# A change to a kernel

A Trainium2 kernel in raw Bass. Each change is traced through the code before it is run; then its result is given, and at the end why.

## The inputs

From the reference program:

~~~python
kernel_name = 'mk_vit_tower_cls_d1_tok_img1024_r4_1972a4'
~~~

The reference program's inputs, by name, type and shape:

~~~text
x: float32 [32, 64, 256, 4]
cls_tok: float32 [1, 1, 256]
L0_tok_Wq_w: float32 [64, 64]
L0_tok_Wq_b: float32 [64]
L0_tok_Wk_w: float32 [64, 64]
L0_tok_Wk_b: float32 [64]
L0_tok_Wv_w: float32 [64, 64]
L0_tok_Wv_b: float32 [64]
L0_tok_w_bias: float32 [256, 256]
L0_tok_out_w: float32 [256, 256]
L0_tok_out_b: float32 [256]
L0_tok_ln_g: float32 [256]
L0_tok_ln_b: float32 [256]
L0_tok_local_mask: bool [256, 256]
L0_attn_Wq: float32 [256, 256]
L0_attn_Wkv: float32 [256, 1280]
L0_attn_Wout: float32 [1024, 256]
L0_ffn_g1: float32 [256]
L0_ffn_Wq: float32 [256, 256]
L0_ffn_Wdkv: float32 [256, 128]
L0_ffn_Wuk: float32 [128, 256]
L0_ffn_Wuv: float32 [128, 256]
L0_ffn_Wo: float32 [256, 256]
L0_ffn_g2: float32 [256]
L0_ffn_gate_w: float32 [256, 8]
L0_ffn_w1: float32 [8, 256, 512]
L0_ffn_w2: float32 [8, 512, 256]
~~~

## The kernel

This version passes the check below. Parts that the changes do not touch are left out, as marked.

~~~python
from contextlib import ExitStack
import numpy as np
import concourse.bass as bass
from concourse import mybir
class Names:
    pass
F32 = mybir.dt.float32
F32R = mybir.dt.float32r
BF16 = mybir.dt.bfloat16
U8 = mybir.dt.uint8
I32 = mybir.dt.int32
U32 = mybir.dt.uint32
# ... lines 13 to 15 left out
P = 128
F, L, H = 64, 256, 4
MODEL = F * H
KT = MODEL // P
LT = L // P
SEQ = L + 1
HEADS, DK, DV = 16, 16, 64
PAIRS = HEADS // 2
# ... lines 24 to 26 left out
NEXP, HID = 8, 512
MT = HID // P
TOKT, TOKW = 5, 128
CHUNK = 66 * P
# ... lines 31 to 33 left out
CROWS = 80
# ... lines 35 to 37 left out
def sbuf(nc, ctx, name, shape, dt=F32):
    return ctx.enter_context(nc.sbuf_tensor(name, shape, dt))
# ... lines 40 to 42 left out
def sems(nc, ctx, *names):
    held = [nc.alloc_semaphore(n) for n in names]
    ctx.callback(release, nc, held)
    return held
def power(pool, out, x, exponent):
    e = exponent[0:out.shape[0], :]
    while len(e.shape) < len(out.shape):
        e = e.unsqueeze(len(e.shape))
    return pool.tensor_tensor(out, x, e.to_broadcast(list(out.shape)), ALU.pow)
def load_constants(nc, v, a):
# ... lines 53 to 58 stand in the diff
        brow = sbuf(nc, ctx, "brow", [P, 768])
        bpart = sbuf(nc, ctx, "bpart", [P, 3, 768], BF16)
        brest = sbuf(nc, ctx, "brest", [P, 2, 768])
# ... lines 62 to 72 left out
        one = sbuf(nc, ctx, "c_one", [1, P])
# ... lines 74 to 78 left out
        mask80 = sbuf(nc, ctx, "mask80", [CROWS, HEADS, DV])
        vb = sbuf(nc, ctx, "c_vb", [CROWS, 1024])
        onesel = sbuf(nc, ctx, "c_onesel", [P, 4])
        ps = ctx.enter_context(nc.psum_tensor("ps0", [P, 8, 512], F32))
        (zeroed, tables, ld_bd, ld_w, ld_mask, ld_bias, ld_cls, all_rows, mask_f, wb_ready, wbT, bias_split,
         cls_stats, cls_norm, cls_T, cls_Tc, cls_proj, cls_sq, cls_ss, cls_rn, cls_unit, cls_vb, cls_mul, cls_sum,
         cls_pair, cls_step, cls_v, identr, cls_lift, cls_rstd, powers, wv_high, ew_done) = sems(
# ... lines 86 to 91 left out
        def _(sp):
# ... lines 93 to 103 left out
            for n, b in enumerate((a.bk, a.bk, a.bv, a.bv, a.bk, a.bk, a.bv, a.bv)):
                sp.dma_start(brow[:, n * F:(n + 1) * F], b.partition_broadcast(P)).then_inc(ld_bias, 16)
            sp.dma_start(brow[:, 512:768], a.out_b.partition_broadcast(P)).then_inc(ld_bias, 16)
            for hh in range(2):
                sp.dma_start(bq[hh * F:(hh + 1) * F, :], a.bq).then_inc(ld_bias, 16)
            sp.wait_ge(zeroed, 8)
            for hh in range(2):
                rows = slice(hh * F, (hh + 1) * F)
                sp.dma_start(v.wkv_bd[rows, hh * F:(hh + 1) * F], a.wkT).then_inc(ld_bd, 16)
                sp.dma_start(v.wkv_bd[rows, P + hh * F:P + (hh + 1) * F], a.wvT).then_inc(ld_bd, 16)
                sp.dma_start(v.wq_bd[rows, hh * F:(hh + 1) * F], a.wqT).then_inc(ld_bd, 16)
            sp.wait_ge(ld_bd, 96)
            for dst, src in ((v.g_ln, a.ln_g), (v.b_ln, a.ln_b), (v.g1, a.g1)):
                sp.dma_start(dst[:], src.partition_broadcast(P)).then_inc(ld_w, 16)
            sp.dma_start(v.cls32[:], a.cls_tok.partition_broadcast(32)).then_inc(ld_w, 16)
            sp.dma_start(v.outw[:], a.out_w.rearrange("(k p) n -> p k n", p=P)).then_inc(ld_w, 16)
            wout_heads = a.wout.rearrange("(c g h e d) n -> c h e d g n", c=2, g=2, h=2, e=2)
            for c in range(2):
                for e in range(2):
# ... lines 123 to 133 stand in the diff
            pool.memset(v.root[:], 0.5).then_inc(powers, 1)
            pool.memset(v.ident[:], 0.0).then_inc(zeroed, 1)
            pool.memset(v.wkv_bd[:], 0.0).then_inc(zeroed, 1)
# ... lines 137 to 150 left out
            pool.memset(mask80[:], 0.0).then_inc(zeroed, 1)
            pool.wait_ge(zeroed, 17)
            pool.affine_select(out=v.ident[:], in_=v.ident[:], compare_op=ALU.not_equal, fill=1.0, base=0,
                               pattern=[[-1, P]], channel_multiplier=1).then_inc(tables, 1)
            pool.wait_ge(tables, 1)
            pool.sem_inc(tables, 2)
            pool.wait_ge(tables, 3)
            pool.affine_select(out=v.causal_q[:], in_=v.causal_q[:], compare_op=ALU.is_ge, fill=MASKED, base=0,
                               pattern=[[0, 2], [-1, P]], channel_multiplier=1).then_inc(tables, 1)
            pool.affine_select(out=v.causal_k[:], in_=v.causal_k[:], compare_op=ALU.is_ge, fill=MASKED, base=1,
                               pattern=[[-1, 2], [1, P + 1]], channel_multiplier=-1).then_inc(tables, 1)
            pool.affine_select(out=onesel[:], in_=onesel[:], compare_op=ALU.not_equal, fill=1.0, base=-DK,
                               pattern=[[-32, 4]], channel_multiplier=1).then_inc(tables, 1)
            pool.affine_select(out=v.blk4[:], in_=v.blk4[:], compare_op=ALU.is_ge, fill=0.0, base=0,
                               pattern=[[-32, 4]], channel_multiplier=1).then_inc(tables, 1)
            pool.wait_ge(tables, 7)
            pool.affine_select(out=v.blk4[:], in_=v.blk4[:], compare_op=ALU.is_ge, fill=0.0, base=31,
                               pattern=[[32, 4]], channel_multiplier=-1).then_inc(tables, 1)
            pool.wait_ge(tables, 8)
            for r in range(3):
                pool.affine_select(out=mask80[:], in_=mask80[:], compare_op=ALU.not_equal, fill=1.0, base=-32 * r,
                                   pattern=[[-1, HEADS], [0, DV]], channel_multiplier=1).then_inc(tables, 1)
                pool.wait_ge(tables, 9 + r)
# ... lines 174 to 180 stand in the diff
            pool.tensor_copy(v.ident_bf[:], v.ident[:]).then_inc(identr, 1)
            pool.wait_ge(powers, 2)
# ... lines 183 to 211 left out
        def _(dve):
# ... lines 213 to 246 left out
            dve.tensor_reduce(ss[:, 0:32], sq[:, 0:512].rearrange("p (g d) -> p g d", d=DK), AX.X,
                              ALU.add).then_inc(cls_ss, 1)
            dve.tensor_reduce(ss[:, 32:48], sq[:, 512:1536].rearrange("p (g d) -> p g d", d=DV), AX.X,
# ... lines 250 to 261 stand in the diff
                              rn[:, 0:32].unsqueeze(2).to_broadcast([1, 32, DK]), ALU.mult).then_inc(cls_unit, 1)
            dve.tensor_tensor(vn[:].rearrange("p (g d) -> p g d", d=DV),
                              ps[0:1, 4:6, :].rearrange("p a (g d) -> p (a g) d", d=DV),
                              rn[:, 32:48].unsqueeze(2).to_broadcast([1, 16, DV]), ALU.mult).then_inc(cls_unit, 1)
            dve.wait_ge(all_rows, 1)
            dve.wait_ge(zeroed, 17)
            dve.wait_ge(tables, 14)
# ... lines 269 to 275 left out
            dve.tensor_tensor(vb[:], ps[0:CROWS, 0:2, :].rearrange("p a n -> p (a n)"),
                              mask80[:].rearrange("p h d -> p (h d)"), ALU.mult).then_inc(cls_vb, 1)
            dve.wait_ge(cls_mul, 6)
            dve.tensor_reduce(sums[:], qkw[:].rearrange("p w (h d) -> p w h d", d=DK), AX.X, ALU.add).then_inc(cls_sum, 1)
# ... lines 280 to 295 left out
            dve.tensor_tensor(pcm[:], pc[0:CROWS, 1], mask80[:, :, 0], ALU.mult).then_inc(cls_step, 1)
# ... lines 297 to 306 left out
        def _(pe):
            pe.wait_ge(tables, 1)
# ... lines 309 to 332 left out
def mixer_and_attention(nc, v, a, nb):
    with ExitStack() as ctx:
# ... lines 335 to 350 left out
        qh = sbuf(nc, ctx, "qh", [P, KT, L], F32R)
        ql = sbuf(nc, ctx, "ql", [P, KT, L], F32R)
# ... lines 353 to 359 stand in the diff
        qm = sbuf(nc, ctx, "qm", [P, LT, HEADS])
        rq = sbuf(nc, ctx, "rq", [P, 2, LT, HEADS])
        km = sbuf(nc, ctx, "km", [P, LT, HEADS])
        rk = sbuf(nc, ctx, "rk", [P, LT, HEADS])
        prl = sbuf(nc, ctx, "prl", [CROWS, L])
        psq = sbuf(nc, ctx, "psq", [CROWS, L])
        racl = sbuf(nc, ctx, "racl", [P, LT, HEADS])
        acl = sbuf(nc, ctx, "acl", [P, 2, LT, HEADS])
        Vr = sbuf(nc, ctx, "Vr", [P, LT, HEADS * DV])
        vsq = sbuf(nc, ctx, "vsq", [P, 2, 512])
        vss = sbuf(nc, ctx, "vss", [P, LT, HEADS])
        vsm = sbuf(nc, ctx, "vsm", [P, LT, HEADS])
        vrn = sbuf(nc, ctx, "vrn", [P, LT, HEADS])
        vc = sbuf(nc, ctx, "vc", [P, LT, HEADS])
        V = sbuf(nc, ctx, "V", [P, 2, LT, HEADS * DV])
        R = sbuf(nc, ctx, "R", [P, 2, 2, LT, L])
        PR = sbuf(nc, ctx, "PR", [P, 2, 2, LT, QCOLS])
        oTs = sbuf(nc, ctx, "oTs", [P, 2, PAIRS, QCOLS])
        osq = sbuf(nc, ctx, "osq", [P, PAIRS, L])
        osums = sbuf(nc, ctx, "osums", [P, L])
        ssb = sbuf(nc, ctx, "ssb", [P, 2, LT, HEADS])
        oss = sbuf(nc, ctx, "oss", [P, 2, LT, HEADS])
        osm = sbuf(nc, ctx, "osm", [P, LT, HEADS])
        orr = sbuf(nc, ctx, "orr", [P, LT, HEADS])
        onm = sbuf(nc, ctx, "onm", [P, LT, HEADS])
        orn = sbuf(nc, ctx, "orn", [P, LT, HEADS])
# ... lines 386 to 392 stand in the diff
        (x_loaded, x2_ready, q_done, kv_done, eq_done, ek_done, ev_done, den_done, den_t, den_r, num_done, y_done,
         hpre_done, ln_stats, ln_rooted, ln_done, h1_done, ln2_stats, ln2_rooted, xn_done, xn_T, xT_done, xh_done,
         xl_done) = sems(
            nc, ctx, "x_loaded", "x2_ready", "q_done", "kv_done", "eq_done", "ek_done", "ev_done", "den_done", "den_t",
            "den_r", "num_done", "y_done", "hpre_done", "ln_stats", "ln_rooted", "ln_done", "h1_done", "ln2_stats",
            "ln2_rooted", "xn_done", "xn_T", "xT_done", "xh_done", "xl_done")
        (kT_done, k_sq, cls_done, prl_done, racl_done, k_lift, k_inv, v_done, v_sq, v_ss, v_lift, v_rn, v_c,
         v_ready, p_sq, p_hi, p_ready, acl_done, qT_done, q_sq, qn_done, q_lift, q_inv) = sems(
            nc, ctx, "kT_done", "k_sq", "cls_done", "prl_done", "racl_done", "k_lift", "k_inv", "v_done",
            "v_sq", "v_ss", "v_lift", "v_rn", "v_c", "v_ready", "p_sq", "p_hi", "p_ready", "acl_done", "qT_done",
# ... lines 403 to 410 stand in the diff
            "sc_spread", "oT_done", "out_done", "h2_done", "h2_stored", "h1_kept", "pool_step")
        block = ctx.enter_context(nc.Block())
        x_flat = a.x.rearrange("n c l h -> n c (l h)")
        BQ, BK0, BK1, BDEN, BNUM, BPRE = 5, 6, 7, 5, 4, 6
        BXT, BKT, BQT, BCLS, BSC, BOUT = 6, 5, 7, 6, 7, 4
        VPIECES = ((0, 0, 4), (0, 1, 5), (1, 0, 7), (1, 1, 4))
# ... lines 417 to 429 left out
        def _(sp):
            def load_x(j):
                src = x_flat[bass.ds(j, 1)].rearrange("n c m -> c (n m)")
                sp.dma_start(xraw[0:F, 4:4 + L * H], src).then_inc(x_loaded, 16)
                sp.dma_start(xraw[F:P, 3:3 + L * H], src).then_inc(x_loaded, 16)
# ... lines 435 to 437 left out
            def keep_parts(tiles, rows, out):
                for n, part in enumerate(tiles):
# ... lines 440 to 451 stand in the diff
                    keep_parts((kh, kl), v.kparts, k_out)
# ... lines 453 to 465 stand in the diff
            sp.wait_ge(x2_ready, 2)
            load_x(2)
# ... lines 468 to 473 left out
            with sp.Fori(1, nb - 3) as i:
                done, at, now = sp.snap(i - 1), sp.snap(i + 3), sp.snap(i + 1)
# ... lines 476 to 478 left out
                load_x(at)
# ... lines 480 to 492 left out
        def _(pool):
# ... lines 494 to 534 left out
            def sample(i, d, before, more):
# ... lines 536 to 540 left out
                if more:
                    value_roots(i + 1, 0)
                    value_scale(i + 1, 0)
# ... lines 544 to 549 stand in the diff
        def _(act):
            def mixer(j):
                act.wait_ge(q_done, j + 1)
                act.activation(eq[:], ps[:, BQ, :].rearrange("p (a n) -> p a n", a=2), ACT.Exp, bias=v.nbq[:],
                               scale=-1.0).then_inc(eq_done, 1)
                for t in range(LT):
                    act.wait_ge(kv_done, LT * j + t + 1)
# ... lines 557 to 562 left out
            def keys(j):
                act.wait_ge(kT_done, j + 1)
                need(act, moved1, 128 * j)
                act.activation(kh[:], ps[:, BKT, :].rearrange("p (c n) -> p c n", c=KT), ACT.Copy)
                act.activation(ksq[:], ps[:, BKT, :].rearrange("p (c n) -> p c n", c=KT), ACT.Square).then_inc(k_sq, 1)
            def class_sims(j):
                act.wait_ge(cls_done, j + 1)
                act.activation(prl[:], ps[0:CROWS, BCLS, 0:L], ACT.Relu).then_inc(prl_done, 1)
                act.activation(racl[:], ps[:, BCLS, CLS:CLS + 32].rearrange("p (t g) -> p t g", t=LT),
                               ACT.Relu).then_inc(racl_done, 1)
            def values(j, n):
                t, half, bank = VPIECES[n]
                act.wait_ge(v_done, 4 * j + n + 1)
                act.activation(Vr[:, t, half * 512:(half + 1) * 512], ps[:, bank, :], ACT.Copy)
                if n >= 2 or not isinstance(j, int) or j > 0:
                    act.wait_ge(v_ss, 4 * j + n - 1)
                act.activation(vsq[:, n % 2], ps[:, bank, :], ACT.Square).then_inc(v_sq, 1)
            def queries(j):
                act.wait_ge(qT_done, j + 1)
                act.activation(qh[:], ps[:, BQT, :].rearrange("p (c n) -> p c n", c=KT), ACT.Copy)
                act.activation(qsq[:], ps[:, BQT, :].rearrange("p (c n) -> p c n", c=KT), ACT.Square).then_inc(q_sq, 1)
# ... lines 584 to 591 stand in the diff
                act.activation(osq[:, p], ps[:, 2 + p % 2, 0:L], ACT.Square).then_inc(o_sq, 1)
            def sums_out(i, b):
                act.wait_ge(o_sums, 2 * i + b + 1)
                act.activation(osums[:], ps[:, SBANK[b], 0:L], ACT.Copy).then_inc(sums_copied, 1)
# ... lines 596 to 652 left out
        def _(dve):
# ... lines 654 to 707 left out
            def key_norms(j):
                dve.wait_ge(kn_done, j + 1)
# ... lines 710 to 717 left out
            def key_lows(j):
                dve.wait_ge(k_sq, j + 1)
                dve.tensor_tensor(kl[:], ps[:, BKT, :].rearrange("p (c n) -> p c n", c=KT), kh[:].bitcast(F32),
                                  ALU.subtract).then_inc(kl_done, 1)
            def query_lows(j):
                dve.wait_ge(q_sq, j + 1)
                dve.tensor_tensor(ql[:], ps[:, BQT, :].rearrange("p (c n) -> p c n", c=KT), qh[:].bitcast(F32),
                                  ALU.subtract).then_inc(ql_done, 1)
# ... lines 726 to 733 left out
            def value_rows(j, e, t):
                dve.wait_ge(v_c, 2 * j + t + 1)
                dve.tensor_tensor(V[:, e, t].rearrange("p (g d) -> p g d", d=DV),
                                  Vr[:, t].rearrange("p (g d) -> p g d", d=DV),
                                  vc[:, t].unsqueeze(2).to_broadcast([P, HEADS, DV]), ALU.mult).then_inc(v_ready, 1)
# ... lines 739 to 744 left out
            def prob(i, d, p):
                dve.wait_ge(relu_done, PAIRS * i + p + 1)
# ... lines 747 to 750 left out
                dve.tensor_tensor(PR[:, p % 2, :, :, 0:L], R[:, p % 2], R[:, p % 2], ALU.mult).then_inc(prob_done, 1)
# ... lines 752 to 755 left out
            def output_norms(i, d):
# ... lines 757 to 763 left out
                dve.wait_ge(o_copied, PAIRS * i + PAIRS)
# ... lines 765 to 771 left out
            def output_scale_turned(i):
                dve.wait_ge(o_scale, 3 * i + 1)
                dve.wait_ge(o_tanh, i + 1)
# ... lines 775 to 781 stand in the diff
                dve.tensor_tensor(scs[32:48], turned[32:48], scs[32:48].bitcast(F32), ALU.subtract).then_inc(sc_split, 1)
            def scale_outputs(i, d, m):
                dve.wait_ge(sc_spread, PAIRS * i + 2 * m + 2)
# ... lines 785 to 898 left out
        def _(pe):
# ... lines 900 to 906 left out
            def mixer_keys(j, t):
                pe.matmul(ps[:, BK0 + t, :], v.ones_bf[0:96, :], v.biasr[0:96, 0:512], start=True, stop=False,
                          skip_group_check=True)
# ... lines 910 to 912 left out
                last.then_inc(kv_done, 1)
# ... lines 914 to 962 left out
            def project_values(j, n):
                t, half, bank = VPIECES[n]
# ... lines 965 to 967 left out
                elif n == 1:
                    pe.wait_ge(kl_done, j + 1)
                elif n == 2:
                    pe.wait_ge(ql_done, j + 1)
# ... lines 972 to 990 left out
            def key_sums(j):
                pe.wait_ge(k_sq, j + 1)
                norm_sums(ksq, KN).then_inc(kn_done, 1)
            def class_products(j):
                pe.wait_ge(k_lift, j + 1)
                for k in range(KT):
                    pe.matmul(ps[0:CROWS, BCLS, 0:L], v.wkc[:, k, :], xT[:, k, :], start=k == 0, stop=k == KT - 1,
                              skip_group_check=True)
                for t in range(LT):
                    for k in range(KT):
                        last = pe.matmul(ps[:, BCLS, CLS + 16 * t:CLS + 16 * t + 16], xT[:, k, t * P:(t + 1) * P],
                                         v.wqc[:, k, :], start=k == 0, stop=k == KT - 1, skip_group_check=True)
                last.then_inc(cls_done, 1)
            def query_sums(j):
                pe.wait_ge(q_sq, j + 1)
                pe.wait_ge(racl_done, j + 1)
# ... lines 1007 to 1021 stand in the diff
                    pe.wait_ge(p_ready, i + 1)
                    pe.wait_ge(v_ready, 2 * i + 2)
                need(pe, o_sq, PAIRS * i + p - 1)
                pe.wait_ge(prob_done, PAIRS * i + p + 1)
                pe.matmul(ps[:, 2 + p % 2, 0:QCOLS], v.vcls3[:, p * P:(p + 1) * P], v.pcl[:, d, :], start=True,
                          stop=False, skip_group_check=True)
                for t in range(LT):
                    for hh in range(2):
                        n = 2 * p + hh
                        last = pe.matmul(ps[64 * hh:64 * hh + 64, 2 + p % 2, 0:QCOLS], V[:, d, t, n * DV:(n + 1) * DV],
                                         PR[:, p % 2, hh, t, :], start=False, stop=True, skip_group_check=True)
                last.then_inc(av_done, 1)
            def head_sums(i, b):
                pe.wait_ge(o_sq, PAIRS * i + 4 * b + 4)
# ... lines 1036 to 1040 left out
                last.then_inc(o_sums, 1)
            def turn_sums(i, b):
                pe.wait_ge(sums_copied, 2 * i + b + 1)
                for t in range(LT):
                    last = pe.matmul(ps[:, SBANK[b], SUMS + 8 * t:SUMS + 8 * t + 8], osums[:, t * P:(t + 1) * P], v.sel8[:],
                                     start=True, stop=True, skip_group_check=True)
                last.then_inc(o_ss, 1)
            def turn_scale(i, more):
# ... lines 1049 to 1051 left out
                for t in range(LT):
                    last = pe.transpose(ps[:, BSC, t * P:(t + 1) * P], osc[:, t, :], v.ident[:])
                last.then_inc(sc_turned, 1)
            def spread_scale(i, m, more):
                if m == 0:
                    pe.wait_ge(sc_split, i + 1)
                    if more:
                        pe.wait_ge(den_t, i + 3)
                elif m >= 2:
# ... lines 1061 to 1067 stand in the diff
                for p in (2 * m, 2 * m + 1):
                    for t in range(LT):
                        last = pe.matmul(ps[:, BOUT, t * MODEL:(t + 1) * MODEL], OT[:, m % 2, p % 2, t * P:(t + 1) * P],
                                         v.wout[:, p, :], start=p == 0 and t == 0, stop=p == PAIRS - 1,
                                         skip_group_check=True)
# ... lines 1073 to 1171 left out
def class_tokens(nc, v, a, nb):
    NP = PAIRS * nb
    NT = NP // P
    with ExitStack() as ctx:
# ... lines 1176 to 1183 left out
        on = sbuf(nc, ctx, "b_on", [P, PAIRS, nb])
# ... lines 1185 to 1192 left out
        cT = v.ccls
# ... lines 1194 to 1198 left out
        ps = ctx.enter_context(nc.psum_tensor("psB", [P, 8, 512], F32))
        (squared, norms_sum, norms, tanhed, scaled, unit, attn_out, h2_done, stat, y_done, ysq_done, rms, hn_done,
         hn_T, hT_done, c_done, cT_done, kv_done, v_copied, k_copied, vT_done, v_turned, spread, sc_turned,
         o_done, x_done, stored, lifted, rooted, x_clear, tables, ld_gate) = sems(
# ... lines 1203 to 1210 left out
        def _(sp):
# ... lines 1212 to 1214 left out
            rows = a.bs[0:nb * SEQ].rearrange("(n s) d -> n s d", s=SEQ)[:, 0, :]
            sp.dma_start(rows, base[:]).then_inc(stored, 16)
# ... lines 1217 to 1219 left out
        def _(pool):
# ... lines 1221 to 1230 left out
            pool.iota(token_no[:, 0], pattern=[[0, LT]], base=0, channel_multiplier=SEQ).then_inc(tables, 1)
            pool.iota(token_no[:, 1:], pattern=[[SEQ, nb], [P, LT]], base=1, channel_multiplier=1).then_inc(tables, 1)
            pool.memset(v.lower[:], 1.0).then_inc(tables, 1)
            pool.memset(v.earlier[:], 1.0).then_inc(tables, 1)
            pool.wait_ge(tables, 4)
# ... lines 1236 to 1248 left out
        def _(dve):
# ... lines 1250 to 1256 left out
            dve.tensor_copy(scx[:], sc[:].unsqueeze(3).to_broadcast([P, NT, 2, P // 2])).then_inc(spread, 1)
# ... lines 1258 to 1279 left out
            dve.tensor_copy(cT[:], ps[:, 3, 0:nb]).then_inc(cT_done, 1)
            dve.wait_ge(kv_done, 1)
# ... lines 1282 to 1292 left out
        def _(pe):
            pe.wait_ge(squared, 1)
            for c in range(NT):
                last = pe.matmul(ps[:, 0, 2 * c:2 * c + 2], sq[:, c * P:(c + 1) * P], v.half2[:, 0:2], start=True, stop=True,
                                 skip_group_check=True)
# ... lines 1298 to 1303 left out
            for pr in range(PAIRS):
                last = pe.matmul(ps[0:nb, 1, 0:MODEL], on[:, pr, :], v.wout[:, pr, :], start=pr == 0,
                                 stop=pr == PAIRS - 1)
# ... lines 1307 to 1314 left out
            last.then_inc(c_done, 1)
            pe.wait_ge(cT_done, 1)
# ... lines 1317 to 1323 stand in the diff
            last.then_inc(vT_done, 1)
            pe.wait_ge(v_turned, 1)
# ... lines 1326 to 1328 left out
def latent_attention(nc, v, a, nb):
    with ExitStack() as ctx:
# ... lines 1331 to 1343 left out
        cT = sbuf(nc, ctx, "m_cT", [P, SEQ])
# ... lines 1345 to 1356 left out
        on = sbuf(nc, ctx, "m_on", [P, LT, MODEL])
# ... lines 1358 to 1374 left out
        both = sbuf(nc, ctx, "r_both", [P, LT, NEXP], BF16)
# ... lines 1376 to 1384 left out
        ps = ctx.enter_context(nc.psum_tensor("psC", [P, 8, 512], F32))
        (pad_done, preset, h2_loaded, vl_done, stored, ln_stats, rooted, y_done, kept, hn_done, hn_T, hT_done, lat_done,
         cT_done, k_done, k_copied, v_done, v_copied, q_done, q_copied, kcls_done, pool_step) = sems(
# ... lines 1388 to 1390 left out
        (s_done, max_done, nm_done, qx_done, t_done, kb_done, exp_done, vc_ready, pv_done, o_copied, back_done, rec_done,
         on_done, on_turned, oT_done, wo_done, x_done, base_done) = sems(
# ... lines 1393 to 1395 left out
        (x_sq, rms, r_rooted, z_done, z_copied, z_turned, zT_done, lg_done, lg_read, rank_step, ranked, chosen, eb_done,
         ex_done, counted, placed, slot_step, gate_step, slots, rows_out, odd_clear) = sems(
# ... lines 1398 to 1401 left out
        BA, BB, OB = 6, 7, 4
# ... lines 1403 to 1420 left out
        def _(sp):
# ... lines 1422 to 1429 left out
            def sample(i, d, before, behind):
                at = (i, i + 1, i + 2, i - 1, 2 * i + 2, 16 * i + 32, 16 * i)
                if not isinstance(i, int):
                    at = [sp.snap(n) for n in at]
# ... lines 1434 to 1454 left out
        def _(pool):
# ... lines 1456 to 1474 left out
            def scatter(i, d):
                first = isinstance(i, int) and i == 2
                rows = slice(0, nb if first else P)
# ... lines 1478 to 1480 left out
                for t in range(1 if first else LT):
                    for s in range(2):
                        if not first or n:
                            pool.wait_ge(rows_out, 16 * n if first else sent(i - 3) + 16 * n)
                        pool.sem_inc(pool_step, 1)
                        pool.indirect_dma_start(
                            v.xg, bass.IndirectOffsetOnAxis(ap=idx[rows, d, s, t:t + 1], axis=0),
                            tn[rows, d, s, t], None).then_inc(rows_out, 16)
# ... lines 1489 to 1512 left out
            pool.memset(V[:, :, :, :, DK:DK + 1], 1.0).then_inc(preset, 1)
# ... lines 1514 to 1526 left out
        def _(act):
# ... lines 1528 to 1530 left out
            def copy_latent(j):
                act.wait_ge(lat_done, j + 1)
                act.activation(cT[:, 1:SEQ], ps[:, BA, 0:L], ACT.Copy).then_inc(cT_done, 1)
# ... lines 1534 to 1546 left out
            def copy_output(i, g):
                act.wait_ge(pv_done, 4 * i + g + 1)
                act.activation(oa[:, g % 2, :], ps[:, OB + g % 2, 0:L], ACT.Copy).then_inc(o_copied, 1)
# ... lines 1550 to 1623 left out
        def _(dve):
# ... lines 1625 to 1651 left out
            def class_keys(j, d):
                dve.tensor_copy(kT[:, d, :, 0], v.kclsT[:, :, bass.ds(j, 1)].rearrange("p a b -> p (a b)")).then_inc(kcls_done, 1)
                need(dve, k_done, 2 * j)
                dve.tensor_copy(cT[:, 0:1], v.ccls[:, bass.ds(j, 1)]).then_inc(kcls_done, 1)
            def last_key(j, d):
                dve.wait_ge(k_copied, 2 * j + 2)
                dve.tensor_tensor(kb[:, d], kT[:, d, :, L:SEQ].to_broadcast([P, GROUPS, 4]),
                                  v.blk4[:].unsqueeze(1).to_broadcast([P, GROUPS, 4]), ALU.mult).then_inc(kb_done, 1)
# ... lines 1660 to 1674 left out
            def lower_queries(i, d, g):
                dve.wait_ge(nm_done, 4 * i + g + 1)
                dve.tensor_tensor(qx[:, g % 2], ps[:, OB + g % 2, L:2 * L], qT[:, d, g], ALU.add).then_inc(qx_done, 1)
            def divide(i, g):
                bank = (BB, BA, BB, BB)[g]
                dve.wait_ge(back_done, 4 * i + g + 1)
                out = ps[:, bank, 0:L].rearrange("p (t h r) -> p t h r", t=LT, h=4)
                dve.reciprocal(rec[:, g % 2], out[:, :, :, DK]).then_inc(rec_done, 1)
# ... lines 1683 to 1822 left out
        def _(pe):
# ... lines 1824 to 1836 left out
            def keys(j, half):
# ... lines 1838 to 1842 left out
                for n in range(2):
                    g = 2 * half + n
                    last = pe.matmul(ps[:, BA + half, n * L:(n + 1) * L], v.wukp[:, g * P:(g + 1) * P], cT[:, 1:SEQ],
                                     start=True, stop=True, skip_group_check=True)
                last.then_inc(k_done, 1)
            def values(j):
                pe.wait_ge(k_copied, 2 * j + 1)
# ... lines 1850 to 1860 stand in the diff
                    pe.wait_ge(k_copied, 2 * j + 2)
                else:
                    pe.wait_ge(v_copied, j + 1)
                for n in range(2):
                    g = 2 * half + n
                    for k in range(KT):
                        last = pe.matmul(ps[:, BA + half, n * L:(n + 1) * L], v.wqp[:, k, g * P:(g + 1) * P], hT[:, k, :],
                                         start=k == 0, stop=k == KT - 1, skip_group_check=True)
# ... lines 1869 to 1889 left out
            def counts(i):
# ... lines 1891 to 1894 left out
                for t in range(LT):
                    for later in range(t + 1, LT + 1):
                        c = FREE + later * NEXP
                        last = pe.matmul(ps[:, CNB, c:c + NEXP], v.ones_bf[:], both[:, t], start=False, stop=True,
                                         skip_group_check=True)
                last.then_inc(counted, 1)
            def scores(i, d, g, first=None):
# ... lines 1902 to 1914 left out
                for t in (1, 0):
                    cols, keys_t = (slice(0, SEQ), SEQ) if t else (slice(SEQ, SEQ + 1 + P), 1 + P)
                    for h in range(4):
                        rows = slice(32 * h, 32 * h + 32)
# ... lines 1919 to 1933 left out
            def lowered_scores(i, d, g):
# ... lines 1935 to 1937 left out
                pe.matmul(ps[0:4, 3, FREE:FREE + 1], kb[:, d, g, :], qx[:, g % 2, L - 1:L], start=False, stop=True,
                          skip_group_check=True)
                for t in range(LT):
                    for h in range(4):
                        rows = slice(32 * h, 32 * h + 32)
# ... lines 1943 to 1946 left out
            def weigh(i, d, g, more=False):
# ... lines 1948 to 1954 left out
                for t in range(LT):
                    for h in range(4):
                        pe.matmul(ps[32 * h:32 * h + 32, OB + g % 2, t * (P - 1):L], V[:, d, t, 4 * g + h, :],
                                  PT[:, g % 2, h, t * L:L + t * (P + 1)], start=t == 0, stop=False,
                                  skip_group_check=True)
                pe.matmul(ps[:, OB + g % 2, L - 1:L], vc[:, d, g, :], pcT[:, g % 2, :], start=False, stop=True,
                          skip_group_check=True).then_inc(pv_done, 1)
            def turn_back(i, g, more):
                pe.wait_ge(o_copied, 4 * i + g + 1)
                bank = (BB, BA, BB, BB)[g]
# ... lines 1965 to 2065 left out
def load_experts(nc, v, a):
    with ExitStack() as ctx:
        n_tab = v.tile_no.shape[1]
        rows = sbuf(nc, ctx, "p_n", [1, NEXP])
# ... lines 2070 to 2078 left out
        moved = sbuf(nc, ctx, "p_moved", [1, n_tab, NEXP])
        expert = sbuf(nc, ctx, "p_e", [1, n_tab])
        row = sbuf(nc, ctx, "p_row", [1, n_tab])
        NST = 4
        stage = sbuf(nc, ctx, "w_stage", [P, NST, KT * HID])
        last_no = sbuf(nc, ctx, "last_no", [P, 1], I32)
        w_loaded = sems(nc, ctx, *[f"w_loaded{n}" for n in range(NST)])
        hi_done, lo_done, idle_clear, misc = sems(nc, ctx, "w_hi", "w_lo", "idle_clear", "d_misc")
        step, tails, cleared = sems(nc, ctx, "p_step", "p_tails", "p_cleared")
# ... lines 2088 to 2091 left out
        def _(sp):
            for n, (h, _, e) in enumerate(parts):
                if n >= NST:
                    sp.wait_ge(lo_done, n - NST + 1)
                if h is v.w1h:
                    src = a.w1[e].rearrange("(k p) n -> p k n", p=P)
                    dst = stage[:, n % NST].rearrange("p (k n) -> p k n", k=KT)
                else:
                    src = a.w2[e].rearrange("(m p) d -> p m d", p=P)
                    dst = stage[:, n % NST].rearrange("p (m d) -> p m d", m=MT)
# ... lines 2102 to 2134 left out
        def _(dve):
# ... lines 2136 to 2160 left out
            dve.tensor_reduce(row[:], moved[:], AX.X, ALU.add).then_inc(step, 1)
# ... lines 2162 to 2168 left out
def experts(nc, v, out):
    with ExitStack() as ctx:
# ... lines 2171 to 2175 left out
        S = sbuf(nc, ctx, "e_S", [P, 2, HID])
# ... lines 2177 to 2180 left out
        ps = ctx.enter_context(nc.psum_tensor("psE", [P, 8, 512], F32))
        x_loaded = sems(nc, ctx, *[f"e_x{d}" for d in range(XD)])
        x_T, x_hi, x_lo, hid_done, silu_done, s_T, s_hi, s_lo, w2_done, y_done, y_free, added0, added1 = sems(
# ... lines 2184 to 2343 left out
def merge(nc, v, out):
    with ExitStack() as ctx:
# ... lines 2346 to 2348 left out
        loaded = sems(nc, ctx, *[f"f_in{n}" for n in range(ND)])
        stored = sems(nc, ctx, *[f"f_st{n}" for n in range(ND)])
        summed, = sems(nc, ctx, "f_sum")
# ... lines 2352 to 2374 left out
def front_stages(nc, v, a, nb):
    with ExitStack() as ctx:
# ... lines 2377 to 2380 left out
        v.wvl = sbuf(nc, ctx, "wvl", [P, KT, 1024], F32R)
        v.wkv_bd = sbuf(nc, ctx, "wkv_bd", [P, 2 * P])
# ... lines 2383 to 2391 stand in the diff
        v.g1 = sbuf(nc, ctx, "g1b", [P, MODEL])
        v.inv_root = sbuf(nc, ctx, "inv_root", [P, 1])
# ... lines 2394 to 2403 left out
        v.wqp = sbuf(nc, ctx, "wqp", [P, KT, GROUPS * P])
        v.wukp = sbuf(nc, ctx, "wukp", [P, GROUPS * P])
# ... lines 2406 to 2412 stand in the diff
        v.vcls3 = sbuf(nc, ctx, "vcls3", [CROWS, 1024], F32R)
        v.pcl = sbuf(nc, ctx, "pcl3", [CROWS, 2, QCOLS], F32R)
        v.oclsT = sbuf(nc, ctx, "oclsT", [P, PAIRS, nb])
# ... lines 2416 to 2422 left out
        v.earlier = sbuf(nc, ctx, "earlier", [P, P], BF16)
# ... lines 2424 to 2427 left out
def build(nc, a, out):
    nb = a.x.shape[0]
# ... lines 2430 to 2440 left out
    v.kparts = nc.dram_tensor("kparts", (KT, 2, 2, P // 2, L), F32, kind="Internal").ap()
    v.qparts = nc.dram_tensor("qparts", (KT, 2, 3, P // 2, L), F32, kind="Internal").ap()
# ... lines 2443 to 2458 left out
def kernel(**inputs):
# ... lines 2460 to 2478 left out
    nb = g["x"].shape[0]
    rows = -(-nb * SEQ // CHUNK) * CHUNK
# ... lines 2481 to 2505 left out
    a.ffn_wq = args["ffn_wq"]
    a.wdkv = args["wdkv"]
    a.wukv = args["wukv"]
# ... lines 2509 to 2514 left out
    a.bs = nc.dram_tensor("bs", (rows, MODEL), F32, kind="Internal").ap()
# ... lines 2516 to 2522 left out
~~~

## The check

Each version is built for the chip and then run in the instruction-level simulator with its race detector on. The run must end, and the outputs must be finite and agree with the reference within bounds. A version can fail by a data race, a semaphore race, a deadlock, NaN or inf, wrong values, a read of memory that it has not written, or a refusal by the build. The simulator fills memory that was never written with NaN and refuses most reads of bytes that still belong to an earlier tile.

## Change 1, to the kernel above

~~~diff
--- before.py
+++ after.py
@@ -53,6 +53,8 @@
     with ExitStack() as ctx:
         wqk0 = sbuf(nc, ctx, "wqk0", [P, KT, 512])
         v.wv = sbuf(nc, ctx, "wv", [P, KT, 1024])
+        wq2 = sbuf(nc, ctx, "wq2", [P, KT, MODEL])
+        wuk = sbuf(nc, ctx, "wuk", [P, MODEL])
         wb = sbuf(nc, ctx, "wb", [P, LT, L])
         mask8 = sbuf(nc, ctx, "mask8", [P, LT, L], U8)
         maskf = sbuf(nc, ctx, "maskf", [P, LT, L])
@@ -123,11 +125,12 @@
                     for hh in range(2):
                         pr = 4 * c + 2 * e
                         sp.dma_start(v.wout[64 * hh:64 * hh + 64, pr:pr + 2, :], wout_heads[c, hh, e]).then_inc(ld_w, 16)
-            sp.dma_start(v.wq2[:], a.ffn_wq.rearrange("(k p) n -> p k n", p=P)).then_inc(ld_w, 16)
+            sp.dma_start(wq2[:], a.ffn_wq.rearrange("(k p) n -> p k n", p=P)).then_inc(ld_w, 16)
             sp.dma_start(v.wdkv[:], a.wdkv.rearrange("(k p) n -> p k n", p=P)).then_inc(ld_w, 16)
-            sp.dma_start(v.wukv[:], a.wukv).then_inc(ld_w, 16)
+            sp.dma_start(wuk[:], a.wukv[:, 0:MODEL]).then_inc(ld_w, 16)
+            sp.dma_start(v.wuv[:], a.wukv[:, MODEL:2 * MODEL]).then_inc(ld_w, 16)
             sp.dma_start(v.wo[:], a.wo.rearrange("(k p) n -> p k n", p=P)).then_inc(ld_w, 16)
-            sp.wait_ge(ld_w, 272)
+            sp.wait_ge(ld_w, 288)
         @block.gpsimd
         def _(pool):
             pool.memset(v.inv_root[:], -0.5).then_inc(powers, 1)
@@ -174,7 +177,7 @@
             for hh in range(2):
                 pool.memset(v.half2[64 * hh:64 * hh + 64, hh:hh + 1], 1.0).then_inc(tables, 1)
                 pool.wait_ge(tables, 12 + hh)
-            pool.tensor_copy(v.ind48[:], mask80[0:48].rearrange("p n d -> p (n d)")).then_inc(tables, 1)
+            pool.tensor_copy(v.ind80[:], mask80[:].rearrange("p n d -> p (n d)")).then_inc(tables, 1)
             pool.wait_ge(tables, 14)
             pool.tensor_copy(v.sel8[:].rearrange("p (g h) -> p g h", h=2),
                              v.ident[:].rearrange("p (g r) -> p g r", r=32)[:, :, 0:2])
@@ -250,12 +253,12 @@
                               ALU.add).then_inc(cls_ss, 1)
             dve.wait_ge(cls_ss, 2)
             dve.tensor_scalar(ss[:], ss[:], L2_EPS ** 2, None, ALU.max).then_inc(cls_lift, 1)
-            dve.wait_ge(ld_w, 272)
+            dve.wait_ge(ld_w, 288)
             for k in range(KT):
                 dve.tensor_scalar(v.wqp[:, k].rearrange("p (h r) -> p h r", r=32)[:, :, 0:DK],
-                                  v.wq2[:, k].rearrange("p (h d) -> p h d", d=DK), DK ** -0.5, None, ALU.mult)
+                                  wq2[:, k].rearrange("p (h d) -> p h d", d=DK), DK ** -0.5, None, ALU.mult)
             dve.tensor_copy(v.wukp[:].rearrange("p (h r) -> p h r", r=32)[:, :, 0:DK],
-                            v.wukv[:, 0:MODEL].rearrange("p (h d) -> p h d", d=DK))
+                            wuk[:].rearrange("p (h d) -> p h d", d=DK))
             dve.wait_ge(cls_rn, 1)
             dve.tensor_tensor(qkn[:].rearrange("p (g d) -> p g d", d=DK),
                               ps[0:1, 3, :].rearrange("p (g d) -> p g d", d=DK),
@@ -353,7 +356,7 @@
         kh = sbuf(nc, ctx, "kh", [P, KT, L], F32R)
         kl = sbuf(nc, ctx, "kl", [P, KT, L], F32R)
         eq, den, yT, ln = (b[:].bitcast(F32) for b in (kh, kl, qh, ql))
-        qs = sbuf(nc, ctx, "qs", [P, PAIRS, L], F32R)
+        qs = sbuf(nc, ctx, "qs", [P, 2, PAIRS, L], F32R)
         ks = sbuf(nc, ctx, "ks", [P, PAIRS, L], F32R)
         qsq = sbuf(nc, ctx, "qsq", [P, KT, L])
         ksq = sbuf(nc, ctx, "ksq", [P, KT, L])
@@ -386,7 +389,7 @@
         ors = sbuf(nc, ctx, "ors", [P, LT, HEADS])
         oth = sbuf(nc, ctx, "oth", [P, LT, HEADS])
         osc = sbuf(nc, ctx, "osc", [P, LT, P])
-        scs = sbuf(nc, ctx, "scs", [48, L], F32R)
+        scs = sbuf(nc, ctx, "scs", [CROWS, L], F32R)
         OT = sbuf(nc, ctx, "OT", [P, 2, 2, L])
         h2 = sbuf(nc, ctx, "h2", [P, LT * MODEL])
         ps = ctx.enter_context(nc.psum_tensor("psA", [P, 8, 512], F32))
@@ -403,8 +406,9 @@
             "q_sq", "qn_done", "q_lift", "q_inv")
         (sim_done, relu_done, prob_done, av_done, o_copied, o_sq, o_ss, ss_done, cleared) = sems(
             nc, ctx, "sim_done", "relu_done", "prob_done", "av_done", "o_copied", "o_sq", "o_ss", "ss_done", "cleared")
-        kl_done, ql_done, k_out, q_out, moved0, moved1, o_sums, sums_copied, kn_done = sems(
-            nc, ctx, "kl_done", "ql_done", "k_out", "q_out", "moved0", "moved1", "o_sums", "sums_copied", "kn_done")
+        kl_done, ql_done, k_out, q_out, moved0, moved1, o_sums, sums_copied, kn_done, other_rows = sems(
+            nc, ctx, "kl_done", "ql_done", "k_out", "q_out", "moved0", "moved1", "o_sums", "sums_copied", "kn_done",
+            "other_rows")
         (o_low, o_lift, o_rooted, o_norms, o_tanh, o_scale, sc_turned, sc_hi, sc_split, sc_spread, oT_done, out_done,
          h2_done, h2_stored, h1_kept, pool_step) = sems(
             nc, ctx, "o_low", "o_lift", "o_rooted", "o_norms", "o_tanh", "o_scale", "sc_turned", "sc_hi", "sc_split",
@@ -440,12 +444,19 @@
                     for hh in range(2):
                         sp.dma_start(rows[:, hh, n].rearrange("c x n -> x c n"),
                                      part[64 * hh:64 * hh + 64].bitcast(F32)).then_inc(out, 16)
-            def lay_out(dst, rows, c, first, moved):
+            def lay_out_keys(c, moved):
                 for hh in range(2):
-                    for at, n in ((0, 0), (32, first)):
+                    for at in (0, 32):
                         to = 64 * hh + at
-                        sp.dma_start(dst[to:to + 32, 4 * c:4 * c + 4].bitcast(F32).rearrange("p m n -> p (m n)"),
-                                     rows[c, hh, n:n + 2].rearrange("a (r m) n -> (a r) (m n)", m=4)).then_inc(moved, 16)
+                        sp.dma_start(ks[to:to + 32, 4 * c:4 * c + 4].bitcast(F32).rearrange("p m n -> p (m n)"),
+                                     v.kparts[c, hh].rearrange("a (r m) n -> (a r) (m n)", m=4)).then_inc(moved, 16)
+            def lay_out_queries(c, moved):
+                for hh in range(2):
+                    for at, n in ((0, 0), (32, 1)):
+                        to = 64 * hh + at
+                        sp.dma_start(qs[to:to + 32, hh, 4 * c:4 * c + 4].bitcast(F32).rearrange("p m n -> p (m n)"),
+                                     v.qparts[c, hh, n:n + 2].rearrange("a (r m) n -> (a r) (m n)",
+                                                                        m=4)).then_inc(moved, 16)
             def spread_heads(j, c):
                 if c == 0:
                     sp.wait_ge(kl_done, j + 1)
@@ -453,13 +464,13 @@
                     sp.wait_ge(ql_done, j + 1)
                     keep_parts((qh, ql, qh), v.qparts, q_out)
                     sp.wait_ge(k_out, 64 * j + 64)
-                    lay_out(ks, v.kparts, 0, 0, moved0)
+                    lay_out_keys(0, moved0)
                     sp.wait_ge(q_out, 96 * j + 96)
-                    lay_out(qs, v.qparts, 0, 1, moved0)
+                    lay_out_queries(0, moved0)
                 else:
                     need(sp, sim_done, PAIRS * j)
-                    lay_out(ks, v.kparts, 1, 0, moved1)
-                    lay_out(qs, v.qparts, 1, 1, moved1)
+                    lay_out_keys(1, moved1)
+                    lay_out_queries(1, moved1)
             load_x(0)
             sp.wait_ge(x2_ready, 1)
             load_x(1)
@@ -544,6 +555,9 @@
                     value_roots(i + 1, 1)
                     value_scale(i + 1, 1)
                     class_parts(i + 1, 1 - d)
+            pool.memset(qs[F:P, 0].bitcast(F32), 0.0).then_inc(other_rows, 1)
+            pool.memset(qs[0:F, 1].bitcast(F32), 0.0).then_inc(other_rows, 1)
+            pool.wait_ge(other_rows, 2)
             front(0, 0)
             samples(pool, sample, lambda i, d: output_roots(i))
         @block.scalar
@@ -584,8 +598,8 @@
             def relu(i, p):
                 act.wait_ge(sim_done, PAIRS * i + p + 1)
                 need(act, prob_done, PAIRS * i + p - 1)
-                act.activation(R[:, p % 2], ps[:, 0:2, :].rearrange("p a (t n) -> p a t n", t=LT),
-                               ACT.Relu).then_inc(relu_done, 1)
+                act.activation(R[:, p % 2].rearrange("p a t n -> p t a n"),
+                               ps[:, 0:2, :].rearrange("p t (a n) -> p t a n", a=2), ACT.Relu).then_inc(relu_done, 1)
             def take_outputs(i, d, p):
                 act.wait_ge(av_done, PAIRS * i + p + 1)
                 act.activation(oTs[:, d, p], ps[:, 2 + p % 2, 0:QCOLS], ACT.Copy).then_inc(o_copied, 1)
@@ -775,7 +789,7 @@
                 for r in range(2):
                     dve.tensor_tensor(osc[:, :, 32 * r:32 * r + HEADS], oth[:], ors[:], ALU.mult).then_inc(o_scale, 1)
             def split_scale(i):
-                turned = ps[0:48, BSC, 0:L]
+                turned = ps[0:CROWS, BSC, 0:L]
                 dve.wait_ge(sc_turned, i + 1)
                 dve.tensor_copy(scs[:], turned).then_inc(sc_hi, 1)
                 dve.wait_ge(sc_hi, i + 1)
@@ -1007,15 +1021,14 @@
                 norm_sums(qsq, QN).then_inc(qn_done, 1)
             def sim(i, p):
                 if p == 0:
+                    pe.wait_ge(other_rows, 2)
                     pe.wait_ge(moved0, 128 * i + 128)
                 elif p == 4:
                     pe.wait_ge(moved1, 128 * i + 128)
                 need(pe, relu_done, PAIRS * i + p)
                 for t in range(LT):
-                    for hh in range(2):
-                        rows = slice(64 * hh, 64 * hh + 64)
-                        last = pe.matmul(ps[:, hh, t * L:(t + 1) * L], ks[rows, p, t * P:(t + 1) * P], qs[rows, p, :],
-                                         start=True, stop=True, skip_group_check=True)
+                    last = pe.matmul(ps[:, t, :].rearrange("p (a n) -> p a n", a=2), ks[:, p, t * P:(t + 1) * P],
+                                     qs[:, :, p, :], start=True, stop=True, skip_group_check=True)
                 last.then_inc(sim_done, 1)
             def attend(i, d, p):
                 if p == 0:
@@ -1061,7 +1074,7 @@
                     pe.wait_ge(oT_done, 4 * i + m - 1)
                 for p in (2 * m, 2 * m + 1):
                     bank = 5 + 2 * (m % 2)
-                    pe.matmul(ps[:, bank, p % 2 * L:(p % 2 + 1) * L], v.ind48[:, p * P:(p + 1) * P], scs[:], start=True,
+                    pe.matmul(ps[:, bank, p % 2 * L:(p % 2 + 1) * L], v.ind80[:, p * P:(p + 1) * P], scs[:], start=True,
                               stop=True, skip_group_check=True).then_inc(sc_spread, 1)
             def project_outputs(i, m):
                 pe.wait_ge(oT_done, 4 * i + m + 1)
@@ -1317,7 +1330,7 @@
             for g in range(GROUPS):
                 pe.matmul(ps[:, 6, g * nb:(g + 1) * nb], v.wukp[:, g * P:(g + 1) * P], cT[:], start=True, stop=True,
                           skip_group_check=True)
-            pe.matmul(ps[0:nb, 4, 0:MODEL], cT[:], v.wukv[:, MODEL:2 * MODEL], start=True, stop=True).then_inc(kv_done, 1)
+            pe.matmul(ps[0:nb, 4, 0:MODEL], cT[:], v.wuv[:], start=True, stop=True).then_inc(kv_done, 1)
             pe.wait_ge(v_copied, 1)
             for k in range(KT):
                 last = pe.transpose(ps[:, 5, k * nb:(k + 1) * nb], vrow[:, k * P:(k + 1) * P], v.ident[0:nb, 0:nb])
@@ -1850,11 +1863,11 @@
                 pe.wait_ge(kcls_done, 2 * j + 2)
                 for t in range(LT):
                     last = pe.matmul(ps[:, BA, t * MODEL:(t + 1) * MODEL], cT[:, t * P:(t + 1) * P],
-                                     v.wukv[:, MODEL:2 * MODEL], start=True, stop=True, skip_group_check=True)
+                                     v.wuv[:], start=True, stop=True, skip_group_check=True)
                 last.then_inc(v_done, 1)
             def last_values(j):
                 pe.wait_ge(cT_done, j + 1)
-                pe.matmul(ps[0:4, OB + 1, L:2 * L], cT[:, L:SEQ].to_broadcast([P, 4]), v.wukv[:, MODEL:2 * MODEL],
+                pe.matmul(ps[0:4, OB + 1, L:2 * L], cT[:, L:SEQ].to_broadcast([P, 4]), v.wuv[:],
                           start=True, stop=True, skip_group_check=True).then_inc(vl_done, 1)
             def queries(j, half):
                 if half:
@@ -2383,9 +2396,8 @@
         v.wq_bd = sbuf(nc, ctx, "wq_bd", [P, P])
         v.outw = sbuf(nc, ctx, "outw", [P, 2, MODEL])
         v.wout = sbuf(nc, ctx, "wout", [P, PAIRS, MODEL])
-        v.wq2 = sbuf(nc, ctx, "wq2", [P, KT, MODEL])
         v.wdkv = sbuf(nc, ctx, "wdkv", [P, KT, P])
-        v.wukv = sbuf(nc, ctx, "wukv", [P, 2 * MODEL])
+        v.wuv = sbuf(nc, ctx, "wuv", [P, MODEL])
         v.wo = sbuf(nc, ctx, "wo", [P, KT, MODEL])
         v.g_ln = sbuf(nc, ctx, "g_ln", [P, MODEL])
         v.b_ln = sbuf(nc, ctx, "b_ln", [P, MODEL])
@@ -2406,7 +2418,7 @@
         v.ind8 = sbuf(nc, ctx, "ind8", [P, 8])
         v.half2 = sbuf(nc, ctx, "half2", [P, 32])
         v.sel8 = sbuf(nc, ctx, "sel8", [P, 8])
-        v.ind48 = sbuf(nc, ctx, "ind48", [48, HEADS * DV], F32R)
+        v.ind80 = sbuf(nc, ctx, "ind80", [CROWS, HEADS * DV], F32R)
         v.ewT = sbuf(nc, ctx, "ewT", [P, LT, L])
         v.wkc = sbuf(nc, ctx, "wkc", [P, KT, CROWS])
         v.wqc = sbuf(nc, ctx, "wqc", [P, KT, HEADS])
~~~

### Trace

1. The hunks in order.
 - load_constants allocates local `wq2` and `wuk`.
 - Four loads become five: `wq2`, `wdkv`, `wuk`, `v.wuv`, `wo`. The `ld_w` waits go from 272 to 288 on SP and DVE.
 - `v.ind48` becomes `v.ind80`, from all of `mask80`.
 - The DVE builds `wqp` and `wukp` from the local tiles.
 - `qs` becomes `[P, 2, PAIRS, L]` and `scs` becomes `[CROWS, L]`. A semaphore `other_rows` is added.
 - `lay_out` splits into a keys form and a queries form.
 - Pool clears two blocks of `qs`.
 - `relu` reorders its axes. `split_scale` reads 80 rows.
 - `sim` becomes one matmul per `t`, over 128 rows and 512 columns.
 - The spread uses `ind80`. Three matmuls use `v.wuv`.
 - The persistent `v.wq2` and `v.wukv` go away; `v.wuv` and `v.ind80` are declared.

2. Does 288 equal the number of increments on `ld_w`? The count is three broadcasts, `cls32`, `outw`, eight `wout` pieces (c, e, hh), then `wq2`, `wdkv`, `wuk`, `wuv` and `wo`. That is 3+1+1+8+5 = 18, and 18·16 = 288. The old count was 17, or 272. The printed waits are both final totals, so a partial sum of 16ths cannot satisfy them early. The Trainium skill's DMA page warns that only the full count means landed data, and the full count is what is awaited.

3. Who reads the moved weights? The DVE reads `wq2` and `wuk` after `dve.wait_ge(ld_w, 288)`, inside the same stage that holds the tiles. `wuk[:]` has 256 columns, split as 16 heads of 16, and lands in `wukp` with stride 32 as before. The second half, `a.wukv[:, MODEL:2 * MODEL]`, is 256 columns into `v.wuv`, and SP waits on it before its block ends. The readers `v.wuv[:]` take `[P, 256]`, the same shape as the old slice, against outputs of width MODEL, L and MODEL (L = 256 too). The names agree in every printed use.

4. Is `ind80` complete when copied? The three affine selects on `mask80` wait on `tables` 9, 10 and 11, and the half2 memsets on 12 and 13; the copy then makes 14. It reads after all three selects and yields `[80, 1024]`, matching `[CROWS, HEADS * DV]`. Its increment is the same single one, so the DVE wait at 14 keeps its meaning. Row 32r+h holds one at head h's 64 columns, for r = 0, 1, 2.

5. Does the third block change the spread value? The spread now gives scs[h] + scs[32+h] + scs[64+h]. `scs[0:16]` is the rounded high part and `scs[32:48]` the low part. Rows 64:80 come from columns 64:80 of `osc` through the transpose. The loop `for r in range(2)` writes only columns 0:16 and 32:48, so columns 64:80 must hold zero.
 The initial fill of `osc` is in left-out lines. `pe.transpose(ps[:, BSC, ...], osc[:, t, :], ...)` already reads all 128 columns in the passing version. Columns 16:32 already met zero weights and had to be finite. A zero fill fits all of this, but no printed line states it; this stays an open dependence.

6. Are the 80 rows legal and ordered? The transpose writes 128 PSUM rows, so `ps[0:CROWS, BSC, 0:L]` is written memory. `sc_turned` precedes the copy, `sc_hi` precedes the subtraction on rows 32:48, and `sc_split` precedes the matmul. Both operands start at partition 0 with 80 rows.

7. Do the layout DMAs put the parts where they belong? For keys the old call used `n = 0` at both offsets. `v.kparts[c, hh]` has two parts, so the whole of it equals `0:2`; (hi, lo) lands at 0 and at 32. For queries the old `first` was 1, giving (hi, lo) and (lo, hi), and the new loop has `((0, 0), (32, 1))`. Each call issues four DMAs, so 64 plus 64 gives 128 per sample on `moved0` and on `moved1`. For j = 0 sim waits 128; for j = 1 it waits 256; the last one follows 128i+128.

8. Do the memsets collide with those DMAs? Queries write partitions 0:64 of block 0 (hh = 0) and 64:128 of block 1 (hh = 1). The memsets cover 64:128 of block 0 and 0:64 of block 1. The two sets are disjoint, so neither needs to be ordered after the other. Nothing printed writes the zero blocks again, so they survive every sample.
 Pool increments `other_rows` to 2 and it never falls in this stage; the PE waits for 2 at each p = 0. Both memsets must be done for 2, so the order of the eight Pool cores does not matter. The Pool wait depends only on its own memsets, so no cycle forms.

9. What does the matmul compute? For pair p and t, `ks[:, p, t*P:(t+1)*P]` is 128×128 and `qs[:, :, p, :]` is 128 by 2×256. Output column block a = 0 contracts rows 0:64 with head 0, while rows 64:128 meet zeros; a = 1 is the mirror. All 128 rows of `ks` are written by the four key DMAs before `moved0` or `moved1` is met, so zeros meet finite data.
 The output is 512 fp32 values, exactly one 2 KiB bank, which the Trainium skill's PSUM page gives as the limit. Each of banks 0 and 1 gets one starting matmul, so no accumulation group is split.

10. Does `relu` undo the new order? PSUM is now bank t with (a, n) inside. The output view `p t a n` of R pairs with `p t (a n)`, so R[a, t, n] gets ps[t, a, n]. Both views are `[P, 2, 2, 256]`, three free dimensions. `prob` and `attend` read R and PR as [hh, t], unchanged.
 `need(pe, relu_done, PAIRS * i + p)` holds the next pair's write until the previous read is done: for p = 1, i = 0 the threshold is 1, and for p = 7 it is 7. `sim_done` still rides on the last matmul of the pair, and TensorE matmuls complete in program order.

11. Reuse of `ks` and `qs` across samples: pieces 4:8 are guarded by `sim_done` at 8j, which now marks the pair's last read as before. Pieces 0:4 follow the earlier waits, and no wait was removed with the restructuring.

12. Is there space? load_constants gains 2048 + 1024 bytes locally and persistent memory loses 2048 + 1024, so that stage is level. The mixer gains 8192 for `qs` and recovers 3072, a net 5120 bytes per partition. `scs` and `ind80` add rows, not bytes per partition. The full total cannot be formed because allocations are left out.

13. The counts, layouts, zero blocks and bank use agree. What remains is the space of the mixer and the fill of `osc` columns 64:80; a non-zero fill would show as wrong values, and lack of room as a refusal. The riskiest new access is the 128-row read of `qs`, closed by `pe.wait_ge(other_rows, 2)` with the `moved` waits. The forecast is a pass.

Verdict before the run: it passes the check (chance of passing: 83 in 100).

### Result

The version passed the check. It also gave the right result on a Trainium2 chip.

## Why change 1 passed

A near version failed with a data race:

~~~text
RaceCondition: Serialization hazard (Pool instruction with Q7 core 0 writing SBUF partitions 64-79 then Pool instruction with Q7 core 4 writing SBUF partitions 64-79): the earlier instruction is Pool instruction #42 and engine Pool is only synchronized with Pool instructions through #41 when the current instruction issues; two Q7 cores both reading, or both writing, the same 16 SBUF partitions at the same time can corrupt data and hang the Pool engine (seen on trn2 hardware). Make the Pool engine wait for the earlier instruction's completion before it issues the current one.
Earlier instruction:
[cut]
~~~

From that version to this one:

~~~diff
--- before.py
+++ after.py
@@ -558,4 +558,5 @@
             pool.memset(qs[F:P, 0].bitcast(F32), 0.0).then_inc(other_rows, 1)
             pool.memset(qs[0:F, 1].bitcast(F32), 0.0).then_inc(other_rows, 1)
+            pool.wait_ge(other_rows, 2)
             front(0, 0)
             samples(pool, sample, lambda i, d: output_roots(i))
~~~

The fragile place is the Pool queue after the two clears. In a Pool compute instruction the Q7 cores count from the operand's start partition, so `pool.memset(qs[F:P, 0].bitcast(F32), 0.0)` has core 0 writing partitions 64-79. A following Pool instruction that starts at partition 0 and covers all 128 has core 4 on those partitions. The Trainium skill's GPSIMD page says that consecutive Pool instructions are not a barrier between the cores. The rule that two cores must not write the same 16 partitions at once comes from the message, which names the hazard as seen on trn2.

`pool.wait_ge(other_rows, 2)` holds Pool until both memsets complete. The near version lacks just that line, and its message fits: core 0, then core 4, both writing 64-79, with Pool synchronized only through #41 and #42 outstanding. Instruction #42 is likely the memset on `qs[F:P, 0]`. The later one is not the second memset, which starts at 0 and spans 64 partitions (cores 0-3); it is likely in `front(0, 0)`, whose body is left out.

The PE's own `pe.wait_ge(other_rows, 2)` cannot stand in for it, as it holds only TensorE. The rest agrees with the code: 18 loads give 288, and each `sim` matmul fills one 2 KiB bank.

The trace in hindsight. The forecast was right, but the line that mattered was not credited. Step 8 says "so the order of the eight Pool cores does not matter"; that is true for the PE's wait only. For the next Pool instruction it matters, since core 0 of the first memset and core 4 of a full-height write meet on 64-79. Step 8 mentions the Pool wait only to exclude a cycle, and step 13 names the PE wait as the closing line. The counts recompute: 288, 128 per sample, 512 columns, net 5120 bytes. Steps 5, 11 and 12 rested on left-out lines: the fill of `osc`, the earlier guard on pieces 0:4, and the space total. The pass settles the room, and the correct values settle columns 64:80 for the run inputs.

To carry over. When a Pool instruction is added on an operand that does not start at partition 0, work out which Q7 core serves each 16 partitions, compare with neighbouring Pool instructions there, and look for a Pool wait on its completion; another engine's wait does not order Pool with itself.
